# A change to a kernel

A Trainium2 kernel in raw Bass for eight cores. Each change is traced through the code before it is run; then its result is given, and at the end why.

## The kernel

This version passes the check below.

~~~python
from contextlib import ExitStack
import concourse.bass as bass
from concourse import mybir
ALU = mybir.AluOpType
ACT = mybir.ActivationFunctionType
AX = mybir.AxisListType
F32 = mybir.dt.float32
F32R = mybir.dt.float32r
I32 = mybir.dt.int32
CORES = 8
BATCH = 1024
ROWS = BATCH // CORES
P = 128
F = 39
D = 16
M = 128
CR = P // D
CHUNKS = ROWS // CR
BLOCKS = [[0], [1]] + [[c, c + 1] for c in range(2, CHUNKS - 2, 2)] + [[CHUNKS - 2], [CHUNKS - 1]]
NB = len(BLOCKS)
WIDEST = 2 * P
HID1, HID2 = 512, 256
H1T, H2T = HID1 // P, HID2 // P
SH = 3
L0 = 7
XP = F + 1
KR = SH * XP
COPIES = -(-(KR + SH * (L0 - 1)) // F)
PARTS = ((0, 3), (3, 6), (6, 7))
NP = len(PARTS)
FIELDS_AT_ONCE = {1: 13, 2: 8}
GATHERS = [-(-F // FIELDS_AT_ONCE[len(b)]) for b in BLOCKS]
GATHERS_BEFORE = 15
GATHERS_IN = [4, 3, 5, 5, 5, 5, 0, 0, 0, 0]
assert GATHERS_BEFORE + sum(GATHERS_IN) == sum(GATHERS) and len(GATHERS_IN) == NB
GATHER0 = [sum(GATHERS[:b]) for b in range(NB)]
ONCHIP = 2
IDS_FIRST = GATHER0[ONCHIP]
FG = FIELDS_AT_ONCE[1]
FU = 4
GROUPS = -(-F // FU)
UNITS = [(b, c, g) for b in range(NB) for g in range(GROUPS) for c in BLOCKS[b]]
UNIT0 = [sum(GROUPS * len(x) for x in BLOCKS[:b]) for b in range(NB)]
UR = 5
PR = 8
AR = 2
W1_PIECES = [(0, 8), (8, 16), (16, 24), (24, 32), (32, 36), (36, F)]
HALF = P // 2
HR = CR // 2
WARM_FIRST, WARM_SECOND = 10, 1
W1_BY_POOL = {12: (4, 5)}
LATE_FROM, LATE_AT_ONCE = 5, 3
def fields_of(g):
    return min(FU, F - FU * g)
ALONE = {0: (1, 3, 5, 6, 8), 1: (1, 3, 5, 7, 9), CHUNKS - 2: (3, 5, 7, 8, 9), CHUNKS - 1: (3, 5, 7, 8)}
def on_vector(c, g):
    if g == 0:
        return False
    if c in ALONE:
        return g in ALONE[c]
    return c % 2 == 0
VECTOR = [u for u in UNITS if on_vector(*u[1:])]
VECTOR_OF = {c: [u for u in VECTOR if u[1] == c] for c in range(CHUNKS)}
SUMMED = [c for c in range(CHUNKS) if VECTOR_OF[c]]
SEEDS = [u for u in UNITS if u[1] in SUMMED and u[2] == 0]
POOLED = [u for u in UNITS if u not in VECTOR and u not in SEEDS]
POOLED_OF = {c: [u for u in POOLED if u[1] == c] for c in range(CHUNKS)}
BY_POOL = [c for c in range(CHUNKS) if POOLED_OF[c]]
LAST = CHUNKS - 1
MIXED = [c for c in BY_POOL if c in SUMMED]
JOINED = [c for c in MIXED if c < 2]
FOLDED = [c for c in BY_POOL if c not in MIXED or c in JOINED]
BY_VECTOR = [c for c in SUMMED if c not in JOINED]
MERGE_GROUPS = (4,)
MERGED = {(b, c, g): (b, c, g + 1) for b in range(2, NB) for c in BLOCKS[b][1:] for g in MERGE_GROUPS}
SUMMANDS_OF = {c: [u for u in POOLED_OF[c] if u not in MERGED and u != UNITS[-1]] for c in range(CHUNKS)}
ADDED = [u for u in POOLED if u in SUMMANDS_OF[u[1]][1:]]
def weighed(u, fields=None):
    at = VECTOR.index(u)
    return sum(fields_of(v[2]) for v in VECTOR[:at]) + (fields_of(u[2]) if fields is None else fields)
def additions(u):
    mine = SUMMANDS_OF[u[1]]
    return ADDED.index(mine[1] if u == mine[0] else u) + 1
def merges(b):
    return [u for u in MERGED if u[0] == b]
def width(b):
    return P * len(BLOCKS[b])
def row0(b):
    return CR * BLOCKS[b][0]
def gather_rows(b, i):
    at = FIELDS_AT_ONCE[len(BLOCKS[b])]
    return min(at, F - at * i) * CR * len(BLOCKS[b])
PE_TURN, PE_G, PE_L0 = 1, 9.5, (5, 6, 8)
DVE_Z, DVE_M0, DVE_SUMS = (0, 0.5, 1.5), 8, 8.5
POOL_JOIN = 0
ACT_COLS, ACT_M0, ACT_G = 1, 7.5, (9.5, 9.5)
FIRST_TURN, FIRST_ROT, FIRST_M0, FIRST_DIAG = 1, 3, (8, 8), 6
FIRST_SPREAD, FIRST_COLS = 0, 1
FIRST_Z, FIRST_L0 = (3, 3, 4), (6, 7, 8)
W1_AFTER = {2: (3,)}
ACT_DIAG, MERGE_LATER = 6.5, 3
def place(b, tenths):
    return int(tenths * len(BLOCKS[b]) * GROUPS / 10)
def parts_at(b, tenths, first):
    return [t if b == 0 else place(b, t) for t in (first if b == 0 else tenths)]
def cin_tower(nc, a, out):
    with ExitStack() as ctx:
        def sb(name, shape, dt=F32):
            return ctx.enter_context(nc.sbuf_tensor(name, shape, dt))
        def ps(name, shape):
            return ctx.enter_context(nc.psum_tensor(name, shape, F32))
        def sem(name):
            return ctx.enter_context(nc.semaphore(name))
        w0 = sb("w0", [P, L0, M])
        w1_hi = sb("w1_hi", [P, F, M], F32R)
        w1_lo = sb("w1_lo", [P, F, M], F32R)
        w2 = sb("w2", [P, F, M])
        wt1 = sb("wt1", [P, 3, HID1])
        wt1_ctx = sb("wt1_ctx", [D, HID1])
        wt2 = sb("wt2", [P, H1T, HID2])
        wt3 = sb("wt3", [P, H2T])
        bt1 = sb("bt1", [P, H1T])
        bt2 = sb("bt2", [P, H2T])
        ident = sb("ident", [P, P])
        mask = sb("mask", [P, HR])
        warm = sb("warm", [P, 1])
        ids = sb("ids", [P, 2, sum(GATHERS)], I32)
        at_row = sb("at_row", [P, sum(GATHERS)], I32)
        emb = sb("emb", [P, sum(GATHERS), D])
        ctx_t = sb("ctx_t", [D, ROWS])
        row_sel = sb("row_sel", [P, CR])
        field_sel = sb("field_sel", [P, P // CR])
        e_x = sb("e_x", [P, F // FG, P])
        x_wrap = sb("x_wrap", [P, 4 * F])
        x_base = sb("x_base", [P, KR])
        base_sb = sb("base_sb", [P, P])
        x_rot = sb("x_rot", [P, 2, L0 + 1, WIDEST])
        z = sb("z", [P, L0, WIDEST])
        m0_hi = sb("m0_hi", [P, 2, WIDEST], F32R)
        m0_lo = sb("m0_lo", [P, 2, WIDEST], F32R)
        x_cols = sb("x_cols", [P, CHUNKS, F])
        prod = sb("prod", [P, PR, FU, M])
        acc_p = sb("acc_p", [P, AR, FU, M])
        half = sb("half", [P, 2, M])
        acc_v = sb("acc_v", [P, AR, FU, M])
        m1 = sb("m1", [P, CHUNKS, M])
        x_diag = sb("x_diag", [P, CHUNKS, F + 1, HR])
        g2 = sb("g2", [P, F + 1, ROWS])
        sums0 = sb("sums0", [P, ROWS])
        sums2 = sb("sums2", [P, ROWS])
        h1 = sb("h1", [P, H1T, ROWS])
        h2 = sb("h2", [P, H2T, ROWS])
        y = sb("y", [1, ROWS])
        w1_in = g2[:, 0:F]
        w0_swapped = prod[:, 0:2].rearrange("p a f m -> p (a f) m")[:, 0:L0]
        u_ps = ps("u_ps", [P, UR, FU * M])
        m0_ps = ps("m0_ps", [P, 512])
        g_ps = [ps("g_ps_low", [P, 512]), ps("g_ps_high", [P, 512])]
        x_dram = {b: nc.dram_tensor(f"x_block{b}", (COPIES * F, CR * len(BLOCKS[b]), D), F32, kind="Internal").ap()
                  for b in range(ONCHIP, NB)}
        s_ids_first = sem("s_ids_first")
        s_ids = sem("s_ids")
        s_at_row = sem("s_at_row")
        s_ident = sem("s_ident")
        s_warm = sem("s_warm")
        s_sel = sem("s_sel")
        s_e_x = sem("s_e_x")
        s_wrap = sem("s_wrap")
        s_rot = sem("s_rot")
        s_base_sb = sem("s_base_sb")
        s_gather = [sem(f"s_gather{col}") for col in range(sum(GATHERS))]
        s_stored = {b: sem(f"s_stored{b}") for b in range(ONCHIP, NB)}
        s_x = {b: sem(f"s_x{b}") for b in range(ONCHIP, NB)}
        s_x_rest = {b: sem(f"s_x_rest{b}") for b in range(ONCHIP, NB)}
        s_w0_in = sem("s_w0_in")
        s_masks = sem("s_masks")
        s_w1_in = [sem(f"s_w1_in{p}") for p in range(len(W1_PIECES))]
        s_w0 = sem("s_w0")
        s_w1_hi = sem("s_w1_hi")
        s_w1_lo = [sem(f"s_w1_lo{p}") for p in range(len(W1_PIECES))]
        s_mask_field = sem("s_mask_field")
        s_late = sem("s_late")
        s_turned = sem("s_turned")
        s_cols = sem("s_cols")
        s_z = sem("s_z")
        s_l0 = sem("s_l0")
        s_m0_hi = sem("s_m0_hi")
        s_m0_lo = sem("s_m0_lo")
        s_sums0 = sem("s_sums0")
        s_u = sem("s_u")
        s_acc = sem("s_acc")
        s_prod = sem("s_prod")
        s_add = sem("s_add")
        s_merged = sem("s_merged")
        s_half = sem("s_half")
        s_fold = sem("s_fold")
        s_seed = sem("s_seed")
        s_join = sem("s_join")
        s_last = sem("s_last")
        s_sum_half = sem("s_sum_half")
        s_sum = sem("s_sum")
        s_diag = sem("s_diag")
        s_g = sem("s_g")
        s_g2 = sem("s_g2")
        s_l2 = sem("s_l2")
        s_z2 = sem("s_z2")
        s_h1_ps = sem("s_h1_ps")
        s_h1_act = sem("s_h1_act")
        s_h2_act = sem("s_h2_act")
        s_h1 = sem("s_h1")
        s_h2_ps = sem("s_h2_ps")
        s_h2 = sem("s_h2")
        s_y_ps = sem("s_y_ps")
        s_y = sem("s_y")
        s_out = sem("s_out")
        LATE = [*((w2[:, lo:hi], a["w2"][:, lo:hi]) for lo, hi in W1_PIECES),
                (wt1[:], a["wt1"]), (wt1_ctx[:], a["wt1_ctx"]), (wt2[:], a["wt2"]),
                (wt3[:], a["wt3"]), (bt1[:], a["bt1"]), (bt2[:], a["bt2"]), (ctx_t[:], a["ctx"])]
        assert len(LATE) <= LATE_AT_ONCE * (NB - LATE_FROM)
        def load_w1(eng, p):
            lo, hi = W1_PIECES[p]
            half = (lo + hi + 1) // 2
            eng.dma_start(w1_in[:, lo:half], a["w1"][:, lo:half]).then_inc(s_w1_in[p], 16)
            eng.dma_start(w1_in[:, half:hi], a["w1"][:, half:hi]).then_inc(s_w1_in[p], 16)
        def load_w0(eng, dst, src):
            half = L0 // 2
            eng.dma_start(dst[0:KR, 0:half], src[:, 0:half]).then_inc(s_w0_in, 16)
            eng.dma_start(dst[0:KR, half:L0], src[:, half:L0]).then_inc(s_w0_in, 16)
        def h1_bank(m):
            return (u_ps[:, (len(UNITS) - UR + m) % UR] if m else m0_ps)[:, 0:ROWS]
        base_ps = m0_ps[:, 2 * P:3 * P]
        def rotated(k0, k1):
            j, at = (0, k0) if k1 <= 3 else (1, k0 - 3)
            return g_ps[j][:, P * at:P * (at + k1 - k0)].rearrange("p (k n) -> p k n", n=P)
        def wait_m1(eng, c):
            if c in BY_VECTOR:
                eng.wait_ge(s_sum, BY_VECTOR.index(c) + 1)
            else:
                eng.wait_ge(s_fold, FOLDED.index(c) + 1)
        def wait_bank(eng, i):
            u = UNITS[i]
            if on_vector(*u[1:]):
                eng.wait_ge(s_acc, weighed(u))
            elif u in SEEDS:
                eng.wait_ge(s_seed, SEEDS.index(u) + 1)
            else:
                eng.wait_ge(s_prod, POOLED.index(u) + 1)
        block = ctx.enter_context(nc.Block())
        @block.sync
        def _(sp):
            def store_x(b):
                rows, at = CR * len(BLOCKS[b]), FIELDS_AT_ONCE[len(BLOCKS[b])]
                for i in range(GATHERS[b]):
                    n, col = gather_rows(b, i), GATHER0[b] + i
                    sp.wait_ge(s_gather[col], 16)
                    sp.dma_start(bass.AP(x_dram[b].tensor, at * i * rows * D, [[D, n], [F * rows * D, COPIES], [1, D]]),
                                 emb[0:n, col, :].unsqueeze(1).broadcast_to([n, COPIES, D])).then_inc(s_stored[b], 16)
            def load_x(b):
                sp.wait_ge(s_stored[b], 16 * GATHERS[b])
                if b >= ONCHIP + 2:
                    sp.wait_ge(s_z, NP * (b - 1))
                    sp.wait_ge(s_turned, b - 1)
                n, slot = width(b), b % 2
                k1 = PARTS[0][1]
                for k, done in ((range(0, k1), s_x[b]), (None, s_x[b]), (range(k1, L0), s_x_rest[b])):
                    if k is None:
                        sp.dma_start(x_rot[0:KR, slot, L0, 0:n],
                                     bass.AP(x_dram[b].tensor, 0, [[0, SH], [n, XP], [1, n]])).then_inc(done, 16)
                    else:
                        sp.dma_start(x_rot[0:KR, slot, k.start:k.stop, 0:n],
                                     bass.AP(x_dram[b].tensor, SH * n * k.start, [[n, KR], [SH * n, len(k)], [1, n]]))\
                            .then_inc(done, 16)
            sp.dma_start(ids[:, :, 0:IDS_FIRST], a["ids"][:, :, 0:IDS_FIRST]).then_inc(s_ids_first, 16)
            sp.dma_start(ident[:], a["ident"]).then_inc(s_ident, 16)
            sp.dma_start(mask[:], a["mask"]).then_inc(s_masks, 16)
            sp.dma_start(ids[:, :, IDS_FIRST:], a["ids"][:, :, IDS_FIRST:]).then_inc(s_ids, 16)
            store_x(ONCHIP)
            for b in range(ONCHIP, NB):
                load_x(b)
                if b >= LATE_FROM:
                    for dst, src in LATE[LATE_AT_ONCE * (b - LATE_FROM):LATE_AT_ONCE * (b - LATE_FROM + 1)]:
                        sp.dma_start(dst, src).then_inc(s_late, 16)
                if b + 1 < NB:
                    store_x(b + 1)
            sp.wait_ge(s_y, 1)
            sp.dma_start(out, y[:]).then_inc(s_out, 16)
            sp.wait_ge(s_out, 16)
        @block.gpsimd
        def _(pool):
            def gather(b, i):
                n, col = gather_rows(b, i), GATHER0[b] + i
                nc.gpsimd.indirect_dma_start(
                    emb[0:n, col, :], None, a["tables"],
                    bass.IndirectOffsetOnAxis(ap=at_row[0:n, col:col + 1], axis=0)).then_inc(s_gather[col], 16)
            def add(u):
                b, c, g = u
                n, nth = fields_of(g), SUMMANDS_OF[c].index(u)
                place_in = BY_POOL.index(c)
                slot = place_in % AR
                pool.wait_ge(s_prod, POOLED.index(u) + 1)
                for merged in (v for v in MERGED if MERGED[v] == u):
                    pool.wait_ge(s_merged, list(MERGED).index(merged) + 1)
                if nth == 1:
                    if place_in >= AR:
                        old = BY_POOL[place_in - AR]
                        if old in FOLDED:
                            pool.wait_ge(s_half, FOLDED.index(old) + 1)
                        else:
                            pool.wait_ge(s_join, MIXED.index(old) + 1)
                    before = prod[:, POOLED.index(SUMMANDS_OF[c][0]) % PR, 0:n]
                else:
                    pool.wait_ge(s_add, additions(SUMMANDS_OF[c][nth - 1]))
                    before = acc_p[:, slot, 0:n]
                nc.gpsimd.tensor_tensor(acc_p[:, slot, 0:n], before, prod[:, POOLED.index(u) % PR, 0:n], ALU.add)\
                    .then_inc(s_add, 1)
            def fold(c):
                nth, slot = FOLDED.index(c), BY_POOL.index(c) % AR
                pool.wait_ge(s_add, additions(SUMMANDS_OF[c][-1]))
                if c in JOINED:
                    pool.wait_ge(s_acc, weighed(VECTOR_OF[c][-1]))
                    nc.gpsimd.tensor_tensor(acc_p[:, slot], acc_p[:, slot], acc_v[:, SUMMED.index(c) % AR], ALU.add)\
                        .then_inc(s_join, 1)
                    pool.wait_ge(s_join, MIXED.index(c) + 1)
                if nth > 0:
                    pool.wait_ge(s_fold, nth)
                nc.gpsimd.tensor_tensor(half[:], acc_p[:, slot, 0:2], acc_p[:, slot, 2:4], ALU.add).then_inc(s_half, 1)
                pool.wait_ge(s_half, nth + 1)
                nc.gpsimd.tensor_tensor(m1[:, c], half[:, 0], half[:, 1], ALU.add).then_inc(s_fold, 1)
            def w1_low(p):
                lo, hi = W1_PIECES[p]
                pool.wait_ge(s_w1_hi, p + 1)
                nc.gpsimd.tensor_tensor(w1_lo[:, lo:hi], w1_in[:, lo:hi], w1_hi[:, lo:hi].bitcast(F32),
                                        ALU.subtract).then_inc(s_w1_lo[p], 1)
            pool.wait_ge(s_ids_first, 16)
            nc.gpsimd.tensor_tensor(at_row[:, 0:IDS_FIRST], ids[:, 0, 0:IDS_FIRST], ids[:, 1, 0:IDS_FIRST], ALU.add)\
                .then_inc(s_at_row, 1)
            pool.wait_ge(s_at_row, 1)
            todo = [(b, i) for b in range(NB) for i in range(GATHERS[b])]
            for n in range(GATHERS_BEFORE):
                if n == IDS_FIRST:
                    pool.wait_ge(s_ids, 16)
                    nc.gpsimd.tensor_tensor(at_row[:, IDS_FIRST:], ids[:, 0, IDS_FIRST:], ids[:, 1, IDS_FIRST:], ALU.add)\
                        .then_inc(s_at_row, 1)
                    pool.wait_ge(s_at_row, 2)
                gather(*todo.pop(0))
                for p in W1_BY_POOL.get(n, ()):
                    w1_low(p)
            for b in range(NB):
                mine = [u for u in POOLED if u[0] == b]
                for n, u in enumerate(mine):
                    if u in ADDED:
                        add(u)
                    share = GATHERS_IN[b]
                    for _ in range(share * (n + 1) // len(mine) - share * n // len(mine)):
                        gather(*todo.pop(0))
                    if u[1] in FOLDED and u[1] not in JOINED and u == POOLED_OF[u[1]][-1]:
                        fold(u[1])
                    if b > 0 and n == POOL_JOIN:
                        for c in BLOCKS[b - 1]:
                            if c in JOINED:
                                fold(c)
            assert not todo
        @block.scalar
        def _(act):
            def copy(dst, src, **kw):
                return nc.scalar.activation(dst, src, ACT.Copy, **kw)
            def move_cols(b):
                n, c0 = len(BLOCKS[b]), BLOCKS[b][0]
                act.wait_ge(s_turned, b + 1)
                if b < ONCHIP:
                    act.wait_ge(s_wrap, 2 * b + 1)
                copy(x_cols[:, c0:c0 + n, :], m0_ps[:, 0:F * n].rearrange("p (c f) -> p c f", f=F)).then_inc(s_cols, 1)
            def copy_base(b):
                act.wait_ge(s_rot, 3 * b + 1)
                if b > 0:
                    act.wait_ge(s_z, NP * b)
                copy(base_sb[0:KR], base_ps[0:KR]).then_inc(s_base_sb, 1)
            def m0_high(b):
                act.wait_ge(s_l0, b + 1)
                if b >= 2:
                    act.wait_ge(s_u, UNIT0[b - 1])
                copy(m0_hi[:, b % 2, 0:width(b)], m0_ps[:, 0:width(b)]).then_inc(s_m0_hi, 1)
            def move_g(b, j):
                n = len(BLOCKS[b])
                act.wait_ge(s_g, 2 * b + j + 1)
                to = g2[:, :, row0(b):row0(b) + CR * n].rearrange("p f (c j r) -> p c j f r", j=2, r=HR)[:, :, j]
                copy(to, g_ps[j][:, 0:n * (F + 1) * HR].rearrange("p (c f r) -> p c f r", c=n, r=HR))\
                    .then_inc(s_g2, 1)
            def diagonal(b):
                cs = slice(BLOCKS[b][0], BLOCKS[b][-1] + 1)
                act.wait_ge(s_cols, b + 1)
                for r in range(HR):
                    copy(x_diag[:, cs, 0:F, r], x_cols[:, cs, :], scale=mask[:, r:r + 1]).then_inc(s_diag, 1)
            def weigh(u):
                b, c, g = u
                i = UNITS.index(u)
                act.wait_ge(s_cols, b + 1)
                if u in SEEDS:
                    nth = SEEDS.index(u)
                    to, done = acc_v[:, nth % AR], s_seed
                    if nth >= AR:
                        old = SUMMED[nth - AR]
                        if old in JOINED:
                            act.wait_ge(s_join, MIXED.index(old) + 1)
                        else:
                            act.wait_ge(s_sum, BY_VECTOR.index(old) + 1)
                else:
                    nth = POOLED.index(u)
                    to, done = prod[:, nth % PR], s_prod
                    if nth >= PR:
                        if POOLED[nth - PR] in MERGED:
                            act.wait_ge(s_merged, list(MERGED).index(POOLED[nth - PR]) + 1)
                        else:
                            act.wait_ge(s_add, additions(POOLED[nth - PR]))
                act.wait_ge(s_u, i + 1)
                for f in range(fields_of(g)):
                    last = copy(to[:, f], u_ps[:, i % UR, M * f:M * (f + 1)],
                                scale=x_cols[:, c, FU * g + f:FU * g + f + 1])
                last.then_inc(done, 1)
            def w1_high(p):
                lo, hi = W1_PIECES[p]
                act.wait_ge(s_w1_in[p], 32)
                copy(w1_hi[:, lo:hi], w1_in[:, lo:hi]).then_inc(s_w1_hi, 1)
            act.wait_ge(s_warm, 1)
            copy(warm[:], warm[:])
            act.wait_ge(s_ids_first, 16)
            load_w0(act, w0, a["w0"])
            load_w0(act, w0_swapped, a["w0_swapped"])
            load_w1(act, 0)
            for p in range(1, len(W1_PIECES)):
                load_w1(act, p)
            w1_high(0)
            move_cols(0)
            copy_base(0)
            w1_high(1)
            w1_high(2)
            m0_high(0)
            w1_high(3)
            act.wait_ge(s_masks, 16)
            for b in range(NB):
                for n, u in enumerate(x for x in UNITS if x[0] == b):
                    if b + 1 < NB:
                        if n == place(b, ACT_COLS):
                            move_cols(b + 1)
                        if b == 0 and n == FIRST_ROT:
                            copy_base(1)
                        if n == (place(b, ACT_M0) if b > 0 else FIRST_M0[0]):
                            m0_high(b + 1)
                    if n == (FIRST_DIAG if b == 0 else place(b, ACT_DIAG) if b + 1 < NB else 0):
                        diagonal(b)
                    for j in range(2):
                        if 0 < b < NB - 2 and n == place(b, ACT_G[j]):
                            move_g(b - 1, j)
                    if u not in VECTOR:
                        weigh(u)
                    if b == 0 and n == 1:
                        w1_high(4)
                        w1_high(5)
            for b in range(NB - 3, NB):
                for j in range(2 if b < NB - 1 else 1):
                    move_g(b, j)
            act.wait_ge(s_late, 16 * len(LATE))
            for m in range(1, H1T, 2):
                act.wait_ge(s_h1_ps, m + 1)
                nc.scalar.activation(h1[:, m], h1_bank(m), ACT.Relu, bias=bt1[:, m:m + 1]).then_inc(s_h1_act, 1)
            act.wait_ge(s_h2_ps, 2)
            nc.scalar.activation(h2[:, 1], g_ps[0][:, 0:ROWS], ACT.Relu, bias=bt2[:, 1:2]).then_inc(s_h2_act, 1)
        @block.vector
        def _(dve):
            def products(b, p):
                k0, k1 = PARTS[p]
                n, w = KR, width(b)
                if b < ONCHIP:
                    if p < 2:
                        dve.wait_ge(s_rot, 3 * b + p + 2)
                    if p == 0:
                        dve.wait_ge(s_base_sb, b + 1)
                    shifted, base = rotated(k0, k1)[0:n], base_sb[0:n].unsqueeze(1)
                else:
                    if p == 0:
                        dve.wait_ge(s_x[b], 32)
                    if p == 1:
                        dve.wait_ge(s_x_rest[b], 16)
                    shifted, base = x_rot[0:n, b % 2, k0:k1, 0:w], x_rot[0:n, b % 2, L0:L0 + 1, 0:w]
                if b > 0:
                    dve.wait_ge(s_l0, b)
                nc.vector.tensor_tensor(z[0:n, k0:k1, 0:w], shifted, base.broadcast_to([n, k1 - k0, w]), ALU.mult)\
                    .then_inc(s_z, 1)
            def selectors():
                dve.wait_ge(s_ident, 16)
                nc.vector.tensor_reduce(row_sel[:], ident[:].rearrange("p (f r) -> p r f", r=CR), AX.X, ALU.add)\
                    .then_inc(s_sel, 1)
                nc.vector.tensor_reduce(field_sel[:], ident[:].rearrange("p (f r) -> p f r", r=CR), AX.X, ALU.add)\
                    .then_inc(s_sel, 1)
            def spread_rows(b, i):
                n, col = gather_rows(b, i), GATHER0[b] + i
                dve.wait_ge(s_gather[col], 16)
                dve.wait_ge(s_sel, 2)
                if b > 0:
                    dve.wait_ge(s_turned, b)
                nc.vector.tensor_tensor(e_x[0:n, i].rearrange("p (r d) -> p r d", d=D),
                                        emb[0:n, col].unsqueeze(1).broadcast_to([n, CR, D]),
                                        row_sel[0:n].unsqueeze(2).broadcast_to([n, CR, D]), ALU.mult).then_inc(s_e_x, 1)
            def wrap_cols(b):
                dve.wait_ge(s_turned, b + 1)
                if b > 0:
                    dve.wait_ge(s_rot, 3 * b)
                nc.vector.tensor_copy(x_wrap[:].rearrange("p (w f) -> p w f", f=F),
                                      m0_ps[:, 0:F].unsqueeze(1).broadcast_to([P, 4, F])).then_inc(s_wrap, 1)
                dve.wait_ge(s_wrap, 2 * b + 1)
                nc.vector.tensor_copy(x_base[:].rearrange("p (s f) -> p s f", f=XP),
                                      x_wrap[:, 0:XP].unsqueeze(1).broadcast_to([P, SH, XP])).then_inc(s_wrap, 1)
            def m0_low(b):
                w = width(b)
                dve.wait_ge(s_m0_hi, b + 1)
                nc.vector.tensor_tensor(m0_lo[:, b % 2, 0:w], m0_ps[:, 0:w], m0_hi[:, b % 2, 0:w].bitcast(F32),
                                        ALU.subtract).then_inc(s_m0_lo, 1)
            def layer0_sums(b):
                nc.vector.tensor_reduce(sums0[:, row0(b):row0(b) + CR * len(BLOCKS[b])],
                                        m0_ps[:, 0:width(b)].rearrange("p (r d) -> p r d", d=D), AX.X, ALU.add)\
                    .then_inc(s_sums0, 1)
            def weigh(u):
                b, c, g = u
                i, slot = UNITS.index(u), SUMMED.index(c) % AR
                nth = VECTOR_OF[c].index(u)
                dve.wait_ge(s_cols, b + 1)
                if nth == 0:
                    dve.wait_ge(s_seed, SUMMED.index(c) + 1)
                dve.wait_ge(s_u, i + 1)
                for f in range(fields_of(g)):
                    acc = acc_v[:, slot, f]
                    if nth > 0:
                        dve.wait_ge(s_acc, weighed(VECTOR_OF[c][nth - 1], f + 1))
                    nc.vector.scalar_tensor_tensor(acc, u_ps[:, i % UR, M * f:M * (f + 1)],
                                                   x_cols[:, c, FU * g + f:FU * g + f + 1], acc, ALU.mult, ALU.add)\
                        .then_inc(s_acc, 1)
            def merge(u):
                one, other = POOLED.index(u), POOLED.index(MERGED[u])
                dve.wait_ge(s_prod, max(one, other) + 1)
                nc.vector.tensor_tensor(prod[:, other % PR], prod[:, one % PR], prod[:, other % PR], ALU.add)\
                    .then_inc(s_merged, 1)
            def join(c, upto):
                acc = acc_v[:, SUMMED.index(c) % AR]
                dve.wait_ge(s_acc, weighed(VECTOR_OF[c][upto - 1]))
                dve.wait_ge(s_add, additions(SUMMANDS_OF[c][-1]))
                nc.vector.tensor_tensor(acc, acc, acc_p[:, BY_POOL.index(c) % AR], ALU.add).then_inc(s_join, 1)
            def add_last():
                n, acc = fields_of(UNITS[-1][2]), acc_v[:, SUMMED.index(LAST) % AR]
                dve.wait_ge(s_acc, weighed(VECTOR_OF[LAST][-1]))
                dve.wait_ge(s_prod, len(POOLED))
                nc.vector.tensor_tensor(acc[:, 0:n], acc[:, 0:n], prod[:, (len(POOLED) - 1) % PR, 0:n], ALU.add)\
                    .then_inc(s_last, 1)
            def sum_up(c):
                nth, acc = BY_VECTOR.index(c), acc_v[:, SUMMED.index(c) % AR]
                if c in MIXED:
                    dve.wait_ge(s_join, MIXED.index(c) + 1)
                else:
                    dve.wait_ge(s_acc, weighed(VECTOR_OF[c][-1]))
                nc.vector.tensor_tensor(acc[:, 0:2], acc[:, 0:2], acc[:, 2:4], ALU.add).then_inc(s_sum_half, 1)
                dve.wait_ge(s_sum_half, nth + 1)
                nc.vector.tensor_tensor(m1[:, c], acc[:, 0], acc[:, 1], ALU.add).then_inc(s_sum, 1)
            def w1_low(p):
                lo, hi = W1_PIECES[p]
                dve.wait_ge(s_w1_hi, p + 1)
                nc.vector.tensor_tensor(w1_lo[:, lo:hi], w1_in[:, lo:hi], w1_hi[:, lo:hi].bitcast(F32),
                                        ALU.subtract).then_inc(s_w1_lo[p], 1)
            nc.vector.memset(warm[:], 0.0).then_inc(s_warm, 1)
            selectors()
            dve.wait_ge(s_masks, 16)
            nc.vector.tensor_copy(x_diag[:, :, F, :], mask[:].unsqueeze(1).broadcast_to([P, CHUNKS, HR]))\
                .then_inc(s_mask_field, 1)
            spread_rows(0, 0)
            dve.wait_ge(s_w0_in, 64)
            nc.vector.tensor_tensor(w0[0:KR], w0[0:KR], w0_swapped[0:KR], ALU.add).then_inc(s_w0, 1)
            spread_rows(0, 1)
            spread_rows(0, 2)
            wrap_cols(0)
            w1_low(0)
            for p in range(NP):
                products(0, p)
            w1_low(1)
            w1_low(2)
            m0_low(0)
            layer0_sums(0)
            for b in range(NB):
                for n, u in enumerate(x for x in UNITS if x[0] == b):
                    if b == 0 and n == FIRST_SPREAD:
                        for i in range(GATHERS[1]):
                            spread_rows(1, i)
                    if b == 0 and n == FIRST_COLS:
                        wrap_cols(1)
                    if b + 1 < NB:
                        for p in range(NP):
                            if n == parts_at(b, DVE_Z, FIRST_Z)[p]:
                                products(b + 1, p)
                        if n == (place(b, DVE_M0) if b > 0 else FIRST_M0[1]):
                            m0_low(b + 1)
                        if n == place(b, DVE_SUMS):
                            layer0_sums(b + 1)
                    for merged in merges(b):
                        if n == UNITS.index(MERGED[merged]) - UNIT0[b] + MERGE_LATER:
                            merge(merged)
                    if b == NB - 1 and n == 0:
                        for c in BLOCKS[b - 1]:
                            join(c, len(VECTOR_OF[c]))
                            sum_up(c)
                    for p in W1_AFTER.get(n, ()) if b == 0 else ():
                        w1_low(p)
                    if u in VECTOR:
                        weigh(u)
                        if u[1] in BY_VECTOR and u[1] not in MIXED and u == VECTOR_OF[u[1]][-1]:
                            sum_up(u[1])
            add_last()
            dve.wait_ge(s_last, 1)
            join(LAST, len(VECTOR_OF[LAST]))
            sum_up(LAST)
            dve.wait_ge(s_g, 2 * NB)
            nc.vector.tensor_copy(g2[:, :, row0(NB - 1) + HR:row0(NB - 1) + CR],
                                  g_ps[1][:, 0:(F + 1) * HR].rearrange("p (f r) -> p f r", r=HR)).then_inc(s_g2, 1)
            dve.wait_ge(s_l2, 1)
            nc.vector.tensor_copy(sums2[:], g_ps[0][:, 0:ROWS]).then_inc(s_z2, 1)
            dve.wait_ge(s_late, 16 * len(LATE))
            for m in range(0, H1T, 2):
                dve.wait_ge(s_h1_ps, m + 1)
                nc.vector.tensor_scalar(h1[:, m], h1_bank(m), bt1[:, m:m + 1], 0.0, ALU.add, ALU.max).then_inc(s_h1, 1)
            dve.wait_ge(s_h2_ps, 1)
            nc.vector.tensor_scalar(h2[:, 0], g_ps[1][:, 0:ROWS], bt2[:, 0:1], 0.0, ALU.add, ALU.max).then_inc(s_h2, 1)
            dve.wait_ge(s_y_ps, 1)
            nc.vector.tensor_copy(y[:], m0_ps[0:1, 0:ROWS]).then_inc(s_y, 1)
        @block.tensor
        def _(pe):
            def place_cols(b, i):
                n = gather_rows(b, i)
                pe.wait_ge(s_e_x, GATHER0[b] + i + 1)
                if b > 0 and i == 0:
                    pe.wait_ge(s_sums0, b)
                last = nc.tensor.matmul(m0_ps[:, FG * i:FG * (i + 1)], e_x[0:n, i], field_sel[0:n, 0:FG],
                                        start=True, stop=True)
                if i == GATHERS[b] - 1:
                    last.then_inc(s_turned, 1)
            def rotate_x(b):
                pe.wait_ge(s_wrap, 2 * b + 2)
                pe.wait_ge(s_cols, b + 1)
                if b > 0:
                    pe.wait_ge(s_z, NP * b)
                nc.tensor.transpose(base_ps[0:KR], x_base[:], ident[:]).then_inc(s_rot, 1)
                for k in range(L0):
                    last = nc.tensor.transpose(rotated(k, k + 1)[0:KR, 0], x_wrap[:, SH * k:SH * k + KR], ident[:])
                    if k in (2, L0 - 1):
                        last.then_inc(s_rot, 1)
            def turn_x(b):
                pe.wait_ge(s_x[b], 32)
                if b > 0:
                    pe.wait_ge(s_sums0, b)
                for k in range(len(BLOCKS[b])):
                    last = nc.tensor.transpose(m0_ps[:, F * k:F * (k + 1)],
                                               x_rot[0:F, b % 2, L0, P * k:P * (k + 1)], ident[0:F, 0:F])
                last.then_inc(s_turned, 1)
            def layer0(b, p):
                w = width(b)
                if p == 0:
                    pe.wait_ge(s_cols, b + 1)
                    pe.wait_ge(s_w0, 1)
                pe.wait_ge(s_z, NP * b + p + 1)
                for k in range(*PARTS[p]):
                    last = nc.tensor.matmul(m0_ps[:, 0:w], w0[0:KR, k], z[0:KR, k, 0:w],
                                            start=(k == 0), stop=(k == L0 - 1))
                if p == NP - 1:
                    last.then_inc(s_l0, 1)
            def inner_products(i):
                b, c, g = UNITS[i]
                if i == UNIT0[b]:
                    pe.wait_ge(s_m0_hi, b + 1)
                lo, hi = FU * g, FU * g + fields_of(g)
                if b == 0:
                    piece = next(p for p, (f0, f1) in enumerate(W1_PIECES) if hi <= f1)
                    pe.wait_ge(s_w1_lo[piece], 1)
                if i >= UR:
                    wait_bank(pe, i - UR)
                cols = slice(P * BLOCKS[b].index(c), P * (BLOCKS[b].index(c) + 1))
                m_hi, m_lo = m0_hi[:, b % 2, cols], m0_lo[:, b % 2, cols]
                w_hi = w1_hi[:, lo:hi].rearrange("p f m -> p (f m)")
                w_lo = w1_lo[:, lo:hi].rearrange("p f m -> p (f m)")
                bank = u_ps[:, i % UR, 0:(hi - lo) * M]
                nc.tensor.matmul(bank, m_hi, w_hi, start=True, stop=False)
                nc.tensor.matmul(bank, m_hi, w_lo, start=False, stop=False)
                if i == UNIT0[b]:
                    pe.wait_ge(s_m0_lo, b + 1)
                nc.tensor.matmul(bank, m_lo, w_hi, start=False, stop=True).then_inc(s_u, 1)
            def layer2_sums(b):
                pe.wait_ge(s_diag, HR * (b + 1))
                if b == 0:
                    pe.wait_ge(s_mask_field, 1)
                else:
                    pe.wait_ge(s_g2, 2 * b)
                for c in BLOCKS[b]:
                    wait_m1(pe, c)
                n = (F + 1) * HR
                for k, c in enumerate(BLOCKS[b]):
                    for j in range(2):
                        on = slice(HALF * j, HALF * (j + 1))
                        last = nc.tensor.matmul(g_ps[j][:, n * k:n * (k + 1)], m1[on, c],
                                                x_diag[on, c].rearrange("p f r -> p (f r)"), start=True, stop=True)
                        if c == BLOCKS[b][-1]:
                            last.then_inc(s_g, 1)
            def layer2():
                pe.wait_ge(s_g2, 2 * NB)
                pe.wait_ge(s_late, 16 * len(LATE))
                for f in range(F):
                    last = nc.tensor.matmul(g_ps[0][:, 0:ROWS], w2[:, f], g2[:, f], start=(f == 0), stop=(f == F - 1))
                last.then_inc(s_l2, 1)
            def hidden1(m, k, values, w):
                last = nc.tensor.matmul(h1_bank(m), w[:, P * m:P * (m + 1)], values, start=(k == 0), stop=(k == 3))
                if k == 3:
                    last.then_inc(s_h1_ps, 1)
            def hidden2():
                for k in range(H1T):
                    if k % 2 == 0:
                        pe.wait_ge(s_h1, k // 2 + 1)
                    else:
                        pe.wait_ge(s_h1_act, k // 2 + 1)
                    for m in range(H2T):
                        last = nc.tensor.matmul(g_ps[1 - m][:, 0:ROWS], wt2[:, k, P * m:P * (m + 1)], h1[:, k],
                                                start=(k == 0), stop=(k == H1T - 1))
                        if k == H1T - 1:
                            last.then_inc(s_h2_ps, 1)
            def output():
                for k, half_done in enumerate((s_h2, s_h2_act)):
                    pe.wait_ge(half_done, 1)
                    last = nc.tensor.matmul(m0_ps[0:1, 0:ROWS], wt3[:, k:k + 1], h2[:, k],
                                            start=(k == 0), stop=(k == H2T - 1))
                last.then_inc(s_y_ps, 1)
            def keep_warm(n, bank, numbers):
                for _ in range(n):
                    nc.tensor.matmul(bank, ident[:], numbers, start=True, stop=True)
            pe.wait_ge(s_ident, 16)
            keep_warm(WARM_FIRST, u_ps[:, UR - 1, 0:P], ident[:])
            for i in range(GATHERS[0]):
                place_cols(0, i)
            rotate_x(0)
            for p in range(NP):
                layer0(0, p)
            keep_warm(WARM_SECOND, u_ps[:, UR - 1, 0:P], ident[:])
            for b in range(NB):
                for n in range(GROUPS * len(BLOCKS[b])):
                    if b + 1 < NB:
                        if b > 0 and n == place(b, PE_TURN):
                            turn_x(b + 1)
                        if b == 0 and n == FIRST_TURN:
                            for i in range(GATHERS[1]):
                                place_cols(1, i)
                        if b == 0 and n == FIRST_ROT:
                            rotate_x(1)
                        for p in range(NP):
                            if n == parts_at(b, PE_L0, FIRST_L0)[p]:
                                layer0(b + 1, p)
                    if 0 < b < NB - 2 and n == place(b, PE_G):
                        layer2_sums(b - 1)
                    inner_products(UNIT0[b] + n)
            layer2_sums(NB - 3)
            pe.wait_ge(s_late, 16 * len(LATE))
            pe.wait_ge(s_sums0, NB)
            for m in range(H1T):
                if m > 0:
                    wait_bank(pe, len(UNITS) - UR + m)
                hidden1(m, 0, sums0[:], wt1[:, 0])
            layer2_sums(NB - 2)
            for m in range(H1T):
                hidden1(m, 1, ctx_t[:], wt1_ctx)
            layer2_sums(NB - 1)
            layer2()
            for m in range(H1T):
                hidden1(m, 2, g2[:, F], wt1[:, 1])
            pe.wait_ge(s_z2, 1)
            for m in range(H1T):
                hidden1(m, 3, sums2[:], wt1[:, 2])
            hidden2()
            output()
def kernel(**inputs):
    import numpy as np
    import concourse.bacc as bacc
    from concourse.bass_utils import run_bass_kernel_spmd
    x = {k: np.asarray(v) for k, v in inputs.items()}
    tables = [x[f"tbl_{f}"] for f in range(F)]
    first_row = np.cumsum([0] + [len(t) for t in tables[:-1]]).astype(np.int32)
    fields = np.zeros((P, sum(GATHERS)), np.int64)
    rows = np.zeros((P, sum(GATHERS)), np.int64)
    for b in range(NB):
        n, at = CR * len(BLOCKS[b]), FIELDS_AT_ONCE[len(BLOCKS[b])]
        for i in range(GATHERS[b]):
            p = np.arange(gather_rows(b, i))
            fields[p, GATHER0[b] + i] = at * i + p // n
            rows[p, GATHER0[b] + i] = row0(b) + p % n
    f0 = x["L0_rec_f0"].reshape(F, F, M)
    field = np.arange(F)
    w0 = np.zeros((KR, L0, M), f0.dtype)
    w0_swapped = np.zeros((KR, L0, M), f0.dtype)
    for k in range(L0):
        for s in range(SH):
            other, on = (field + s + SH * k) % F, XP * s + field
            if s + SH * k <= F // 2:
                w0[on, k] = f0[field, other]
            if 0 < s + SH * k <= F // 2:
                w0_swapped[on, k] = f0[other, field]
    p = np.arange(P)
    shared = {
        "tables": np.concatenate(tables, axis=0),
        "w0": w0, "w0_swapped": w0_swapped,
        "w1": x["L0_rec_f1"].reshape(F, M, M).transpose(1, 0, 2),
        "w2": x["L0_rec_f2"].reshape(F, M, M).transpose(1, 0, 2),
        "wt1": x["W_top1"][:3 * M].reshape(3, M, HID1).transpose(1, 0, 2),
        "wt1_ctx": x["W_top1"][3 * M:],
        "wt2": x["W_top2"].reshape(H1T, P, HID2).transpose(1, 0, 2),
        "wt3": x["W_top3"].reshape(H2T, P).T,
        "bt1": x["b_top1"].reshape(H1T, P).T,
        "bt2": x["b_top2"].reshape(H2T, P).T,
        "ident": np.eye(P, dtype=np.float32),
        "mask": (p[:, None] // D % HR == np.arange(HR)[None, :]).astype(np.float32),
    }
    shared = {k: np.ascontiguousarray(v) for k, v in shared.items()}
    per_core = []
    for core in range(CORES):
        mine = slice(ROWS * core, ROWS * (core + 1))
        own = {"ids": np.stack([x["ids"][mine][rows, fields], first_row[fields]], axis=1),
               "ctx": np.ascontiguousarray(x["dense_ctx"][mine].T)}
        per_core.append({f"in_{k}": v for k, v in {**shared, **own}.items()})
    nc = bacc.Bacc("TRN2", target_bir_lowering=False, num_devices=CORES)
    args = {k[3:]: nc.dram_tensor(k, v.shape, mybir.dt.from_np(v.dtype), kind="ExternalInput").ap()
            for k, v in per_core[0].items()}
    out = nc.dram_tensor("out", (ROWS, 1), F32, kind="ExternalOutput").ap()
    cin_tower(nc, args, out.rearrange("r o -> o r"))
    r = run_bass_kernel_spmd(nc, per_core, core_ids=list(range(CORES)))
    return np.concatenate([r.results[core]["out"] for core in range(CORES)], axis=0)
~~~

## The check

Each version is built for the chip and then run in the instruction-level simulator with its race detector on. The run must end, and the outputs must be finite and agree with the reference within bounds. A version can fail by a data race, a semaphore race, a deadlock, NaN or inf, wrong values, a read of memory that it has not written, or a refusal by the build. The simulator fills memory that was never written with NaN and refuses most reads of bytes that still belong to an earlier tile.

## Change 1, to the kernel above

~~~diff
--- before.py
+++ after.py
@@ -173,6 +173,7 @@
         s_x = {b: sem(f"s_x{b}") for b in range(ONCHIP, NB)}
         s_x_rest = {b: sem(f"s_x_rest{b}") for b in range(ONCHIP, NB)}
         s_w0_in = sem("s_w0_in")
+        s_w0_swapped_in = sem("s_w0_swapped_in")
         s_masks = sem("s_masks")
         s_w1_in = [sem(f"s_w1_in{p}") for p in range(len(W1_PIECES))]
         s_w0 = sem("s_w0")
@@ -222,10 +223,10 @@
             half = (lo + hi + 1) // 2
             eng.dma_start(w1_in[:, lo:half], a["w1"][:, lo:half]).then_inc(s_w1_in[p], 16)
             eng.dma_start(w1_in[:, half:hi], a["w1"][:, half:hi]).then_inc(s_w1_in[p], 16)
-        def load_w0(eng, dst, src):
+        def load_w0(eng, dst, src, done):
             half = L0 // 2
-            eng.dma_start(dst[0:KR, 0:half], src[:, 0:half]).then_inc(s_w0_in, 16)
-            eng.dma_start(dst[0:KR, half:L0], src[:, half:L0]).then_inc(s_w0_in, 16)
+            eng.dma_start(dst[0:KR, 0:half], src[:, 0:half]).then_inc(done, 16)
+            eng.dma_start(dst[0:KR, half:L0], src[:, half:L0]).then_inc(done, 16)
         def h1_bank(m):
             return (u_ps[:, (len(UNITS) - UR + m) % UR] if m else m0_ps)[:, 0:ROWS]
         base_ps = m0_ps[:, 2 * P:3 * P]
@@ -274,6 +275,9 @@
             sp.dma_start(ident[:], a["ident"]).then_inc(s_ident, 16)
             sp.dma_start(mask[:], a["mask"]).then_inc(s_masks, 16)
             sp.dma_start(ids[:, :, IDS_FIRST:], a["ids"][:, :, IDS_FIRST:]).then_inc(s_ids, 16)
+            sp.wait_ge(s_w0_swapped_in, 32)
+            for p in range(1, len(W1_PIECES)):
+                load_w1(sp, p)
             store_x(ONCHIP)
             for b in range(ONCHIP, NB):
                 load_x(b)
@@ -424,11 +428,10 @@
             act.wait_ge(s_warm, 1)
             copy(warm[:], warm[:])
             act.wait_ge(s_ids_first, 16)
-            load_w0(act, w0, a["w0"])
-            load_w0(act, w0_swapped, a["w0_swapped"])
+            load_w0(act, w0, a["w0"], s_w0_in)
+            load_w0(act, w0_swapped, a["w0_swapped"], s_w0_swapped_in)
+            act.wait_ge(s_w0_in, 32)
             load_w1(act, 0)
-            for p in range(1, len(W1_PIECES)):
-                load_w1(act, p)
             w1_high(0)
             move_cols(0)
             copy_base(0)
@@ -570,7 +573,8 @@
             nc.vector.tensor_copy(x_diag[:, :, F, :], mask[:].unsqueeze(1).broadcast_to([P, CHUNKS, HR]))\
                 .then_inc(s_mask_field, 1)
             spread_rows(0, 0)
-            dve.wait_ge(s_w0_in, 64)
+            dve.wait_ge(s_w0_in, 32)
+            dve.wait_ge(s_w0_swapped_in, 32)
             nc.vector.tensor_tensor(w0[0:KR], w0[0:KR], w0_swapped[0:KR], ALU.add).then_inc(s_w0, 1)
             spread_rows(0, 1)
             spread_rows(0, 2)
~~~

### Trace

1. The diff, hunk by hunk.
- Hunk 1 adds one semaphore, `s_w0_swapped_in`.
- Hunk 2 gives `load_w0` a parameter `done`; its two DMAs increment `done` by 16 each in place of `s_w0_in`.
- Hunk 3 puts, on the SP queue, a wait for `s_w0_swapped_in` at 32 and `load_w1(sp, p)` for p = 1..5. They write `w1_in` (a view of `g2`) and increment `s_w1_in[1..5]`.
- Hunk 4 changes the ACT queue: both `load_w0` calls name a semaphore, `act.wait_ge(s_w0_in, 32)` stands before `load_w1(act, 0)`, and the loop over pieces 1..5 is gone.
- Hunk 5 splits the Vector wait at 64 into two waits at 32.

2. Semaphore count. `CHUNKS` = 16, so there are 10 blocks: 4 single and 6 double. `GATHERS` is 3 for a single block (39/13) and 5 for a double one (ceil 39/8), 42 in all. That gives 42 `s_gather`, 3 × 8 for `s_stored`, `s_x`, `s_x_rest`, 6 `s_w1_in`, 6 `s_w1_lo`, and 49 singles: 127, now 128. The Trainium skill's overview page gives 256 per NeuronCore. The declaration sits before the engine blocks, so each closure finds the name.

3. Values of `s_w0_in`. Its increments now come only from `load_w0(act, w0, a["w0"], s_w0_in)`, two DMAs of k range 0:3 and 3:7, for a total of 32. Its waits are at 32, by ACT and by Vector. Could a wait at 32 be met with only part of the data? The DMA page of the Trainium skill says that with two DMAs in flight on one semaphore an intermediate value does not tell which has landed; 32 is the full sum here, so both must have landed. `s_w0_swapped_in` likewise receives 16 + 16 and nothing else; its waits, by SP and Vector, are at 32. No increment beyond that exists and nothing clears either semaphore, so no wait can be met by an unintended increment.

4. The Vector add. It reads `w0[0:KR]` and `w0_swapped[0:KR]` and writes `w0`. It needs all four DMAs. `dve.wait_ge(s_w0_in, 32)` covers two and `dve.wait_ge(s_w0_swapped_in, 32)` the other two. Together they are exactly what 64 demanded before. The rows are 0:KR = 0:120 on both sides, so no unwritten row is read.

5. The bytes of `w0_swapped` are `prod` slots 0 and 1. Does ACT write `prod` slot 0 before the add has read it? ACT's `weigh` waits `s_u` at i+1; PE issues that matmul after `layer0(0, 0)`, which has `pe.wait_ge(s_w0, 1)`. The add increments `s_w0`. The DMA write is before the add by the wait of step 4. That chain does not pass through the altered lines beyond that wait.

6. `s_w1_in[p]`, piece by piece. Piece 0 = (0, 8): `half` = 4, ACT issues 0:4 and 4:8, sum 32. Piece 3 = (24, 32): SP issues 24:28 and 28:32, sum 32. Piece 5 = (36, 39): (36+39+1)//2 = 38, SP issues 36:38 and 38:39, sum 32. `w1_high(p)` waits 32 on its own piece's semaphore. Each piece has one issuer, since ACT's loop was removed and SP's range starts at 1. No piece is missing or doubled.

7. Readers of `w1_in`, given that pieces 1..5 now come from another queue. ACT formerly issued them and still waited `s_w1_in[p]` for completion, so the order of data never rested on the queue. `w1_high(p)` reads after `act.wait_ge(s_w1_in[p], 32)`. `w1_low(p)` on Vector and on Pool also reads `w1_in`; it waits `s_w1_hi` at p + 1. ACT calls 0, 1, 2, 3, 4, 5 in that order, so count p + 1 follows the wait for piece p. DMA to ACT to Vector or Pool is a closed chain, with no step on issue order alone.

8. `g2` is overwritten later by `move_g`. Could that overtake a SP write or a `w1_low` read? The first `move_g` runs in block 1 and waits `s_g`. PE's `layer2_sums(0)` is issued in block 1, after block 0's `inner_products`, each with `pe.wait_ge(s_w1_lo[piece], 1)`; group 9 has hi = 39 and uses piece 5. So every `w1_low`, and thus every SP load, has finished before. Nothing touches columns 8:39 of `g2`, those of pieces 1..5, before the SP loads.

9. Deadlock at start. SP sends `ids` first part, `ident`, `mask`, the rest of `ids`, then waits `s_w0_swapped_in`. ACT issues those DMAs after `s_warm` (Vector's first `memset`) and `s_ids_first` (SP's first DMA). Neither needs anything behind SP's wait. ACT's own new wait is on DMAs already issued just above it. Vector's waits for `s_ident`, `s_masks` and gather 0 rest on SP lines before the wait and on Pool, whose `s_ids` also precedes it. So both new waits are satisfied.

10. Deadlock later: do the SP loads or the delayed `store_x(2)` close a cycle? Pool stops after gather 12 in `w1_low(4)` for `s_w1_hi` at 5. ACT reaches `w1_high(4)` after unit 1 of block 0; unit 0 is a seed weighed by ACT, unit 1 is Vector's. ACT needs pieces 1..3 before that, whose loads SP issues with only the w0_swapped wait ahead. SP then waits in `store_x(2)` on gathers 6..10, which Pool has issued before index 12. The w1 loads stand before those waits, so up to `w1_high(4)` ACT does not depend on a gather through SP. Open chain, no cycle.

11. Legality. The SP queue takes a plain HWDGE copy, no cast: `a["w1"]` is F32 and `g2` is F32. 128 partitions give 16 engines; rows of at most 4 × 512 bytes are far from 65,535 descriptors per engine. The shapes match: [128, n, 128] on both sides.

12. Weighing. The change staggers load traffic: `w0` before w1 piece 0, and `w0_swapped` before the other pieces. The riskiest new access is SP's DMA into `g2` read by ACT; `act.wait_ge(s_w1_in[p], 32)` closes it. The split semaphore is covered by Vector's two waits. No fault was found; a pass is the forecast.

Verdict before the run: it passes the check (chance of passing: 96 in 100).

### Result

The version passed the check.

## Why change 1 passed

A near version failed with a semaphore race:

~~~text
SemaphoreRace: Activation (I-576) waits for semaphore $176 s_w0_in >= 32, which can be met by Activation (I-571) (incremented it to 16), Activation (I-572) (incremented it to 32) and also by Activation (I-573) (incremented it to 48), Activation (I-574) (incremented it to 64): on hardware the wait may pass after either.
~~~

From that version to this one:

~~~diff
--- before.py
+++ after.py
@@ -174,4 +174,5 @@
         s_x_rest = {b: sem(f"s_x_rest{b}") for b in range(ONCHIP, NB)}
         s_w0_in = sem("s_w0_in")
+        s_w0_swapped_in = sem("s_w0_swapped_in")
         s_masks = sem("s_masks")
         s_w1_in = [sem(f"s_w1_in{p}") for p in range(len(W1_PIECES))]
@@ -223,8 +224,8 @@
             eng.dma_start(w1_in[:, lo:half], a["w1"][:, lo:half]).then_inc(s_w1_in[p], 16)
             eng.dma_start(w1_in[:, half:hi], a["w1"][:, half:hi]).then_inc(s_w1_in[p], 16)
-        def load_w0(eng, dst, src):
+        def load_w0(eng, dst, src, done):
             half = L0 // 2
-            eng.dma_start(dst[0:KR, 0:half], src[:, 0:half]).then_inc(s_w0_in, 16)
-            eng.dma_start(dst[0:KR, half:L0], src[:, half:L0]).then_inc(s_w0_in, 16)
+            eng.dma_start(dst[0:KR, 0:half], src[:, 0:half]).then_inc(done, 16)
+            eng.dma_start(dst[0:KR, half:L0], src[:, half:L0]).then_inc(done, 16)
         def h1_bank(m):
             return (u_ps[:, (len(UNITS) - UR + m) % UR] if m else m0_ps)[:, 0:ROWS]
@@ -275,5 +276,5 @@
             sp.dma_start(mask[:], a["mask"]).then_inc(s_masks, 16)
             sp.dma_start(ids[:, :, IDS_FIRST:], a["ids"][:, :, IDS_FIRST:]).then_inc(s_ids, 16)
-            sp.wait_ge(s_w0_in, 64)
+            sp.wait_ge(s_w0_swapped_in, 32)
             for p in range(1, len(W1_PIECES)):
                 load_w1(sp, p)
@@ -428,6 +429,6 @@
             copy(warm[:], warm[:])
             act.wait_ge(s_ids_first, 16)
-            load_w0(act, w0, a["w0"])
-            load_w0(act, w0_swapped, a["w0_swapped"])
+            load_w0(act, w0, a["w0"], s_w0_in)
+            load_w0(act, w0_swapped, a["w0_swapped"], s_w0_swapped_in)
             act.wait_ge(s_w0_in, 32)
             load_w1(act, 0)
@@ -573,5 +574,6 @@
                 .then_inc(s_mask_field, 1)
             spread_rows(0, 0)
-            dve.wait_ge(s_w0_in, 64)
+            dve.wait_ge(s_w0_in, 32)
+            dve.wait_ge(s_w0_swapped_in, 32)
             nc.vector.tensor_tensor(w0[0:KR], w0[0:KR], w0_swapped[0:KR], ALU.add).then_inc(s_w0, 1)
             spread_rows(0, 1)
~~~

The risky place is ACT's new `act.wait_ge(s_w0_in, 32)`, which stands after both `load_w0` calls. It is sound only if nothing but the two `w0` DMAs can carry that semaphore to 32.

In the near version all four loads incremented `s_w0_in`. The message says the wait at 32 can be met by I-571 and I-572 (to 16 and 32) and also by I-573 and I-574 (to 48 and 64). I-573 and I-574 are the two `w0_swapped` DMAs, since the only four increments of `s_w0_in` come from the two `load_w0` calls on ACT's queue and these two are issued third and fourth.

Here `load_w0(act, w0_swapped, a["w0_swapped"], s_w0_swapped_in)` sends those two elsewhere. `s_w0_in` then totals 16 + 16 = 32, exactly the awaited value. Vector's single wait at 64 is split into 32 on each semaphore, so its add still follows all four DMAs.

The message gives the rule: a wait must not be reachable by different increments, that is, by one that is ordered neither after the wait nor after the increments it counts. The Trainium skill's DMA page supports it: engines finish independently, and a second DMA's early completions can fill the count for the first. In the unchanged kernel the only wait on `s_w0_in` was at the full 64, which needs every increment.

Whether ACT would go on too early on a chip in the near version: not run.

The trace in hindsight. Step 3 decided it: it asked whether a wait at 32 could be met by part of the data and counted 16 + 16 for each semaphore. Steps 4 and 9 cover Vector's join of both semaphores and the start-up order. The recount agrees: 42 + 24 + 12 + 49 = 127 semaphores, 128 with the new one; `store_x(2)` waits for gathers 6 to 10, issued before index 12. Step 11 rested on unprinted input dtypes for "`a["w1"]` is F32"; the unchanged kernel issued the same copies from ACT. The pass settles, for the simulator, the deadlock doubts of steps 9 and 10 and the `g2` order of step 8.

To carry over. When a wait for part of a semaphore's total is added while later DMAs still increment the same semaphore, check that only the intended DMAs can reach the awaited value; giving each awaited group its own semaphore, and making every consumer of both groups wait for both, keeps this kernel sound.
